# A change to a kernel

A Trainium2 kernel in Tile for eight cores. Each change is traced through the code before it is run; then its result is given, and at the end why.

## The inputs

From the reference program:

~~~python
kernel_name = 'mk_xattn_ffn_d1_seqx_r4_23e59d'
~~~

The reference program's inputs, by name, type and shape, before any split over the cores:

~~~text
x: bfloat16 [8, 256, 256]
ctx_768: bfloat16 [8, 256, 192]
L0_xattn_Wq: bfloat16 [256, 256]
L0_xattn_Wk: bfloat16 [256, 192]
L0_xattn_Wv: bfloat16 [256, 192]
L0_xattn_Wo: bfloat16 [256, 256]
L0_xattn_bo: bfloat16 [256]
L0_ffn_gw: bfloat16 [256, 32]
L0_ffn_gb: bfloat16 [32]
L0_ffn_w1: bfloat16 [32, 256, 128]
L0_ffn_b1: bfloat16 [32, 128]
L0_ffn_w3: bfloat16 [32, 256, 128]
L0_ffn_b3: bfloat16 [32, 128]
L0_ffn_w2: bfloat16 [32, 128, 256]
L0_ffn_b2: bfloat16 [32, 256]
L0_ffn_sw1: bfloat16 [256, 256]
L0_ffn_sb1: bfloat16 [256]
L0_ffn_sw3: bfloat16 [256, 256]
L0_ffn_sb3: bfloat16 [256]
L0_ffn_sw2: bfloat16 [256, 256]
L0_ffn_sb2: bfloat16 [256]
~~~

## The kernel

This version passes the check below.

~~~python
from contextlib import ExitStack
import concourse.bass as bass
from concourse import mybir
from concourse.libnrt import PhysicalAddress
from concourse.masks import make_identity
from concourse.replica_groups import get_dma_mask_from_physical, logical_to_physical_core_id
F32 = mybir.dt.float32
BF = mybir.dt.bfloat16
ALU = mybir.AluOpType
ACT = mybir.ActivationFunctionType
AX = mybir.AxisListType
MEM = bass.MemoryType
ET = mybir.EngineType
def input_shard_spec():
    ax = ("core_a", "core_b", "hbm")
    return {"x": (ax, None, None), "ctx_768": (ax, None, None)}
def kernel(tc, ins, outs):
    nc = tc.nc
    out = outs[0]
    E, NH, T, D, C, I = 32, 4, 2, 256, 192, 128
    LAG = 20
    with ExitStack() as es:
        cp = es.enter_context(tc.tile_pool(name="const", bufs=1))
        wk = es.enter_context(tc.tile_pool(name="work", bufs=2))
        sp_ = es.enter_context(tc.tile_pool(name="sp", bufs=6))
        gp = es.enter_context(tc.tile_pool(name="gp", bufs=LAG + 4))
        dram = es.enter_context(tc.tile_pool(name="dram", bufs=1, space=MEM.DRAM))
        ps = es.enter_context(tc.tile_pool(name="ps", bufs=6, space=MEM.PSUM))
        yp = es.enter_context(tc.tile_pool(name="yp", bufs=1, space=MEM.PSUM))
        x_sb = cp.tile([128, T, D], BF, name="x_sb")
        ctx_sb = cp.tile([128, T, C], BF, name="ctx_sb")
        wq_sb = cp.tile([128, 2, D], BF, name="wq_sb")
        wk_sb = cp.tile([128, 2, C], BF, name="wk_sb")
        wv_sb = cp.tile([128, 2, C], BF, name="wv_sb")
        wo_sb = cp.tile([128, 2, D], BF, name="wo_sb")
        bo_sb = cp.tile([128, D], BF, name="bo_sb")
        gb_sb = cp.tile([128, E], BF, name="gb_sb")
        gw_sb = cp.tile([128, 2, E], BF, name="gw_sb")
        bstack = cp.tile([128, I], BF, name="bstack")
        b2_sb = cp.tile([128, D], BF, name="b2_sb")
        sw1_sb = cp.tile([128, 2, D], BF, name="sw1_sb")
        sw3_sb = cp.tile([128, 2, D], BF, name="sw3_sb")
        sw2_sb = cp.tile([128, 2, D], BF, name="sw2_sb")
        w1_sb = cp.tile([128, E, 2, I], BF, name="w1_sb")
        w3_sb = cp.tile([128, E, 2, I], BF, name="w3_sb")
        w2_sb = cp.tile([128, E, D], BF, name="w2_sb")
        ident = cp.tile([128, 128], BF, name="ident")
        warm = cp.tile([128, 512], BF, name="warm")
        every = [cp.tile([128, 8, D], BF, name=f"every{t}") for t in range(T)]
        mine = [cp.tile([128, D], BF, name=f"mine{t}") for t in range(T)]
        nc.sync.dma_start(out=x_sb[:], in_=ins["x"].rearrange("b (t p) d -> p (b t) d", p=128))
        nc.scalar.dma_start(out=ctx_sb[:], in_=ins["ctx_768"].rearrange("b (p t) d -> p (b t) d", p=128))
        nc.sync.dma_start(out=wk_sb[:], in_=ins["L0_xattn_Wk"].rearrange("(p t) d -> p t d", p=128))
        nc.scalar.dma_start(out=wq_sb[:], in_=ins["L0_xattn_Wq"].rearrange("(t p) d -> p t d", p=128))
        nc.sync.dma_start(out=wv_sb[:], in_=ins["L0_xattn_Wv"].rearrange("(t p) d -> p t d", p=128))
        nc.sync.dma_start(out=wo_sb[:], in_=ins["L0_xattn_Wo"].rearrange("(t p) d -> p t d", p=128))
        nc.vector.memset(warm[:], 0.0)
        make_identity(nc, ident[:])
        epst = cp.tile([128, 1], F32, name="epst")
        nc.vector.memset(epst[:], 1e-5)
        v_sb = cp.tile([128, T, NH, 65], BF, name="v_sb")
        nc.vector.memset(v_sb[:, :, :, 64:65], 1.0)
        ones1 = cp.tile([128, 128], BF, name="ones1")
        nc.vector.memset(ones1[:], 1.0)
        nc.gpsimd.memset(bo_sb[:], 0.0)
        nc.gpsimd.memset(gb_sb[:], 0.0)
        nc.gpsimd.memset(bstack[:], 0.0)
        nc.gpsimd.memset(b2_sb[:], 0.0)
        xn = cp.tile([128, T, D], BF, name="xn")
        st = cp.tile([128, T, 6], F32, name="st")
        mv = cp.tile([128, T, 2], F32, name="mv")
        lg1 = cp.tile([128, T], F32, name="lg1")
        rs1 = cp.tile([128, T], F32, name="rs1")
        es.enter_context(tc.manual_schedule(engines={ET.PE, ET.Activation, ET.DVE, ET.Pool}))
        nc.scalar.preload_act_table_set("natural_log_exp_and_others")
        for t in range(T):
            nc.vector.bn_stats(out=st[:, t], in_=x_sb[:, t])
            nc.vector.bn_aggr(out=mv[:, t], in_=st[:, t])
            nc.scalar.activation(lg1[:, t:t + 1], mv[:, t, 1:2], ACT.Ln, bias=epst[:, 0:1], scale=1.0)
            nc.scalar.activation(rs1[:, t:t + 1], lg1[:, t:t + 1], ACT.Exp, scale=-0.5)
        cwpad = cp.tile([128, T, 128], BF, name="cwpad")
        nc.gpsimd.dma_start(out=bo_sb[0:1, :], in_=ins["L0_xattn_bo"][None, :])
        nc.gpsimd.dma_start(out=gw_sb[:], in_=ins["L0_ffn_gw"].rearrange("(p k) e -> p k e", k=2))
        nc.gpsimd.dma_start(out=gb_sb[0:1, :], in_=ins["L0_ffn_gb"][None, :])
        nc.gpsimd.dma_start(out=bstack[0:32, :], in_=ins["L0_ffn_b1"][:, :])
        nc.gpsimd.dma_start(out=bstack[32:64, :], in_=ins["L0_ffn_b3"][:, :])
        nc.gpsimd.dma_start(out=bstack[64:66, :], in_=ins["L0_ffn_sb1"].rearrange("(a i) -> a i", a=2))
        nc.gpsimd.dma_start(out=bstack[66:68, :], in_=ins["L0_ffn_sb3"].rearrange("(a i) -> a i", a=2))
        nc.gpsimd.memset(cwpad[:], 0.0)
        nc.gpsimd.memset(cwpad[:, :, 32:33], 1.0)
        nc.gpsimd.dma_start(out=b2_sb[0:32, :], in_=ins["L0_ffn_b2"][:, :])
        nc.gpsimd.dma_start(out=b2_sb[32:33, :], in_=ins["L0_ffn_sb2"][None, :])
        for t in range(T):
            nc.gpsimd.memset(every[t][:], 0.0)
        nc.sync.dma_start(out=sw1_sb[:], in_=ins["L0_ffn_sw1"].rearrange("(p k) f -> p k f", k=2))
        nc.sync.dma_start(out=sw3_sb[:], in_=ins["L0_ffn_sw3"].rearrange("(p k) f -> p k f", k=2))
        CH = 4
        for e0 in range(0, E, CH):
            sl = slice(e0, e0 + CH)
            nc.sync.dma_start(out=w1_sb[:, sl], in_=ins["L0_ffn_w1"][sl].rearrange("e (p k) i -> p e k i", k=2))
            nc.sync.dma_start(out=w3_sb[:, sl], in_=ins["L0_ffn_w3"][sl].rearrange("e (p k) i -> p e k i", k=2))
        nc.sync.dma_start(out=sw2_sb[:], in_=ins["L0_ffn_sw2"].rearrange("(j p) f -> p j f", p=128))
        for e0 in range(0, E, CH):
            sl = slice(e0, e0 + CH)
            nc.sync.dma_start(out=w2_sb[:, sl], in_=ins["L0_ffn_w2"][sl].rearrange("e i d -> i e d"))
        def bank(shape, dt=F32):
            return ps.tile(shape, dt, name="bank", tag="bank")
        y = [yp.tile([128, 512], F32, name=f"y{t}") for t in range(T)]
        def fill(n, cols=256):
            for _ in range(n):
                nc.tensor.matmul(y[0][:, 0:cols], lhsT=warm[:, 0:128], rhs=warm[:, 0:cols], start=True, stop=True)
        def copy(eng, dst, src):
            if eng == "act":
                nc.scalar.copy(dst, src)
            else:
                nc.vector.tensor_copy(dst, src)
        def tr(srcs, b=None):
            n = srcs[0].shape[-1]
            if b is None:
                b = bank([128, len(srcs), 128], BF)
            for i, s in enumerate(srcs):
                nc.tensor.transpose(b[0:n, i, :], s, ident[:])
            return b[0:n]
        def mm(o, l, r, start=True, stop=True, skip=False):
            nc.tensor.matmul(o, lhsT=l, rhs=r, start=start, stop=stop, skip_group_check=skip)
        f2 = lambda ap: ap.rearrange("p t q -> p (t q)")
        ctxT = cp.tile([96, 2, T, 128], BF, name="ctxT")
        wqT = cp.tile([128, 2, 2, 128], BF, name="wqT")
        wkT = cp.tile([96, 2, 256], BF, name="wkT")
        wvT = cp.tile([96, 2, 256], BF, name="wvT")
        woT = cp.tile([128, 2, 2, 128], BF, name="woT")
        xnT = cp.tile([128, T, 2, 128], BF, name="xnT")
        kT = cp.tile([128, 2, 256], BF, name="kT")
        biasT = cp.tile([128, 68], F32, name="biasT")
        fl = lambda tl: tl[:].rearrange("p c t q -> p (c t) q")
        inter = lambda tl: tl[:].rearrange("q c (p t) -> q c t p", t=2)
        quad = lambda b: b.rearrange("q (c t) p -> q c t p", t=2)
        qT = cp.tile([128, T, 2, 128], BF, name="qT")
        def norm1(t):
            nc.vector.tensor_scalar(out=xn[:, t], in0=x_sb[:, t], scalar1=mv[:, t, 0:1], scalar2=rs1[:, t:t + 1],
                                    op0=ALU.subtract, op1=ALU.mult)
        def tr_x(t):
            b = tr([xn[:, t, d * 128:(d + 1) * 128] for d in range(2)])
            copy("dve", xnT[:, t], b)
        def q_mm(t):
            b = bank([128, 2, 128])
            for o in range(2):
                for c in range(2):
                    mm(b[:, o], wqT[:, c, o], xnT[:, t, c], c == 0, c == 1)
            if t == 0:
                nc.vector.tensor_scalar(out=qT[:, t], in0=b[:], scalar1=0.125, scalar2=None, op0=ALU.mult)
            else:
                nc.scalar.activation(qT[:, t], b[:], ACT.Copy, scale=0.125)
        fill(10)
        bc = tr([ctx_sb[:, t, c * 96:(c + 1) * 96] for c in range(2) for t in range(T)])
        b = tr([wk_sb[:, o, c * 96:(c + 1) * 96] for c in range(2) for o in range(2)])
        copy("act", inter(wkT), quad(b))
        b = tr([wq_sb[:, o, d * 128:(d + 1) * 128] for d in range(2) for o in range(2)])
        copy("act", fl(wqT), b)
        norm1(0)
        copy("dve", fl(ctxT), bc)
        norm1(1)
        tr_x(0)
        bk = bank([128, 2, 256])
        for o in range(2):
            for c in range(2):
                mm(bk[:, o], wkT[:, c, o * 128:(o + 1) * 128], f2(ctxT[:, c]), c == 0, c == 1)
        copy("act", kT[:], bk[:])
        tr_x(1)
        q_mm(0)
        bwv = tr([wv_sb[:, o, c * 96:(c + 1) * 96] for c in range(2) for o in range(2)])
        q_mm(1)
        copy("dve", wvT[:].rearrange("q c p -> q (c p)"), bwv.rearrange("q n p -> q (n p)"))
        P_sb = cp.tile([128, T, 2, 2, 256], BF, name="P_sb")
        PT_sb = cp.tile([128, T, 2, 4, 128], BF, name="PT_sb")
        nmax = cp.tile([128, T, 2, 2], F32, name="nmax")
        half = [slice(0, 64), slice(64, 128)]
        sb_, pt_, av_, bp_ = {}, {}, {}, {}
        def scores(t):
            for hh in range(2):
                sb_[t, hh] = bank([128, 2, 256])
                for pr in range(2):
                    mm(sb_[t, hh][:, pr], qT[half[hh], t, pr], kT[half[hh], pr])
        def rowmax(t, hh):
            nc.vector.tensor_reduce(out=nmax[:, t, hh], in_=sb_[t, hh][:], axis=AX.X, op=ALU.max, negate=True)
        def exp_(t, hh):
            for pr in range(2):
                nc.scalar.activation(P_sb[:, t, hh, pr], sb_[t, hh][:, pr], ACT.Exp, bias=nmax[:, t, hh, pr:pr + 1])
        def tr_p(t, hh):
            pt_[t, hh] = tr([P_sb[:, t, hh, pr, kt * 128:(kt + 1) * 128] for pr in range(2) for kt in range(T)])
        def cp_p(t, hh):
            copy("dve", PT_sb[:, t, hh], pt_[t, hh])
        def av(t, hh):
            if hh == 0:
                av_[t] = y[1][:, 0:NH * 65].rearrange("p (h w) -> p h w", h=NH) if t == 0 else bank([128, NH, 65])
            for pr in range(2):
                for kt in range(T):
                    mm(av_[t][:, 2 * pr + hh], PT_sb[:, t, hh, 2 * pr + kt], v_sb[:, kt, 2 * pr + hh],
                       hh == 0 and kt == 0 and pr == 0, hh == 1 and kt == 1 and pr == 1, True)
        scores(0)
        scores(1)
        bv = y[1][:].rearrange("p (t d) -> p t d", t=2)
        for t in range(T):
            for c in range(2):
                mm(bv[:, t], ctxT[:, c, t], wvT[:, c], c == 0, c == 1)
        rowmax(0, 0)
        exp_(0, 0)
        rowmax(0, 1)
        exp_(0, 1)
        rowmax(1, 0)
        copy("act", v_sb[:, :, :, 0:64], bv.rearrange("p t (h w) -> p t h w", h=NH))
        fill(2)
        tr_p(0, 0)
        cp_p(0, 0)
        exp_(1, 0)
        fill(1)
        tr_p(0, 1)
        cp_p(0, 1)
        b = tr([wo_sb[:, o, d * 128:(d + 1) * 128] for d in range(2) for o in range(2)])
        copy("act", fl(woT), b)
        rowmax(1, 1)
        exp_(1, 1)
        av(0, 0)
        av(0, 1)
        tr_p(1, 0)
        o_sb = cp.tile([128, T, D], BF, name="o_sb")
        oT = cp.tile([128, 2, T, 128], BF, name="oT")
        x1 = cp.tile([128, T, D], F32, name="x1")
        xn2 = cp.tile([128, T, D], BF, name="xn2")
        xn2T = cp.tile([128, 2, T, 128], BF, name="xn2T")
        st2 = cp.tile([128, T, 6], F32, name="st2")
        mv2 = cp.tile([128, T, 2], F32, name="mv2")
        lg2 = cp.tile([128, T], F32, name="lg2")
        rs2 = cp.tile([128, T], F32, name="rs2")
        rden = cp.tile([128, T, NH], F32, name="rden")
        def norm_o(t):
            nc.vector.reciprocal(rden[:, t], av_[t][:, :, 64])
            nc.vector.tensor_tensor(out=o_sb[:, t].rearrange("p (h w) -> p h w", h=NH), in0=av_[t][:, :, 0:64],
                                    in1=rden[:, t, :, None].to_broadcast([128, NH, 64]), op=ALU.mult)
        def tr_o(t, eng, bb=None):
            b = tr([o_sb[:, t, c * 128:(c + 1) * 128] for c in range(2)], bb)
            copy(eng, oT[:, :, t], b)
        def resid(t):
            mm(bp_[t][:], ident[:], x_sb[:, t], True, False)
            mm(bp_[t][:], ones1[:], bo_sb[:], False, False)
        def proj(t):
            for c in range(2):
                mm(bp_[t][:], oT[:, c, t], f2(woT[:, c]), False, c == 1)
        def stats(t):
            nc.vector.bn_stats(out=st2[:, t], in_=bp_[t][:])
            nc.vector.bn_aggr(out=mv2[:, t], in_=st2[:, t])
        def rstd(t):
            nc.scalar.activation(lg2[:, t:t + 1], mv2[:, t, 1:2], ACT.Ln, bias=epst[:, 0:1], scale=1.0)
            nc.scalar.activation(rs2[:, t:t + 1], lg2[:, t:t + 1], ACT.Exp, scale=-0.5)
        def norm2(t):
            nc.vector.tensor_scalar(out=xn2[:, t], in0=bp_[t][:], scalar1=mv2[:, t, 0:1], scalar2=rs2[:, t:t + 1],
                                    op0=ALU.subtract, op1=ALU.mult)
        def tr2(t, eng):
            b = tr([xn2[:, t].rearrange("p (d k) -> p k d", k=2)[:, k] for k in range(2)], bp_["tr2"][:, t])
            copy(eng, xn2T[:, :, t], b)
        def gate_mm(t):
            if t == 0:
                bp_["g"] = bank([128, T, E])
            for k in range(2):
                mm(bp_["g"][:, t], xn2T[:, k, t], gw_sb[:, k], k == 0, False)
            mm(bp_["g"][:, t], ones1[:], gb_sb[:], False, True)
        xr = [f2(xn2T[:, k]) for k in range(2)]
        n = E + 2
        gt, hb, g2s = {}, {}, {}
        def weights(i):
            if i < 2:
                return ([sw1_sb[:, k, i * 128:(i + 1) * 128] for k in range(2)],
                        [sw3_sb[:, k, i * 128:(i + 1) * 128] for k in range(2)])
            return [w1_sb[:, i - 2, k] for k in range(2)], [w3_sb[:, i - 2, k] for k in range(2)]
        def stage1_mm(i, t=None):
            if i not in hb:
                if i < 2:
                    hb[i] = y[i][:].rearrange("p (j c) -> p j c", j=2)
                else:
                    hb[i] = bank([128, 2, 256])
            cs = slice(0, 256) if t is None else slice(t * 128, (t + 1) * 128)
            for j, w in enumerate(weights(i)):
                for k in range(2):
                    mm(hb[i][:, j, cs], w[k], xr[k][:, cs], k == 0, k == 1)
        def stage1_el(i):
            bc1, bc3 = (64 + i, 66 + i) if i < 2 else (i - 2, 30 + i)
            h = hb.pop(i)
            s = sp_.tile([128, 256], BF, name="s")
            nc.scalar.activation(s[:], h[:, 0], ACT.Silu, bias=biasT[:, bc1:bc1 + 1])
            g = gp.tile([128, 256], BF, name="g")
            nc.vector.scalar_tensor_tensor(out=g[:], in0=h[:, 1], scalar=biasT[:, bc3:bc3 + 1], in1=s[:],
                                           op0=ALU.add, op1=ALU.mult)
            gt[i] = g
        g2p = es.enter_context(tc.tile_pool(name="g2p", bufs=1))
        cwT = cp.tile([128, T, 128], BF, name="cwT")
        cwb = [cp.tile([128, 8, T * 128], BF, name=f"cwb{i}") for i in range(4)]
        def gated(i):
            g = gt.pop(i)
            if i >= 2:
                g2 = g2p.tile([128, 256], BF, name=f"g2_{i}")
                eng = nc.gpsimd if i % 4 == 3 else nc.vector
                eng.tensor_tensor(out=g2[:], in0=g[:], in1=cwb[(i - 2) // 8][:, (i - 2) % 8], op=ALU.mult)
                g = g2
            g2s[i] = g
        def stage2(i, t, last):
            w2 = sw2_sb[:, i] if i < 2 else w2_sb[:, i - 2]
            mm(y[t][:, 0:256], g2s[i][:, t * 128:(t + 1) * 128], w2, False, last, True)
        norm_o(0)
        bp_[0] = bank([128, D])
        resid(0)
        cp_p(1, 0)
        fill(1)
        tr_o(0, "act")
        tr_p(1, 1)
        cp_p(1, 1)
        bias_b = tr([bstack[:]])
        bo1 = bank([128, 2, 128], BF)
        bp_[1] = bank([128, D])
        proj(0)
        resid(1)
        stats(0)
        rstd(0)
        av(1, 0)
        av(1, 1)
        norm_o(1)
        norm2(0)
        fill(2)
        tr_o(1, "act", bo1)
        fill(1)
        bp_["tr2"] = bank([128, T, 2, 128], BF)
        tr2(0, "act")
        nc.scalar.copy(x1[:, 0], bp_[0][:])
        proj(1)
        stats(1)
        rstd(1)
        copy("dve", biasT[:, None, :], bias_b[:, :, 0:68])
        for i in range(2):
            stage1_mm(i, 0)
        gate_mm(0)
        for i in range(2, 5):
            stage1_mm(i, 0)
        norm2(1)
        tr2(1, "dve")
        nc.scalar.copy(x1[:, 1], bp_[1][:])
        gate_mm(1)
        for i in range(5):
            stage1_mm(i, 1)
        G = T * 8
        mx = wk.tile([128, T], F32, name="mx")
        ls = wk.tile([128, T, E], F32, name="ls")
        pe_ = wk.tile([128, T, E], F32, name="pe_")
        sm = wk.tile([128, T], F32, name="sm")
        rsm = wk.tile([128, T], F32, name="rsm")
        pmx = wk.tile([128, G, 2], F32, name="pmx")
        pmn = wk.tile([128, G, 2], F32, name="pmn")
        prs = wk.tile([128, G, 3], F32, name="prs")
        gs = wk.tile([128, T, 8], F32, name="gs")
        g8 = wk.tile([128, T, 8], F32, name="g8")
        keep = wk.tile([128, T, 8], F32, name="keep")
        msk = wk.tile([128, T, E], F32, name="msk")
        mskn = wk.tile([128, T, E], F32, name="mskn")
        e8 = wk.tile([128, T, 8], F32, name="e8")
        V = nc.vector
        lgs = bp_["g"]
        V.tensor_reduce(out=mx[:], in_=lgs[:], axis=AX.X, op=ALU.max)
        V.tensor_tensor(out=ls[:], in0=lgs[:], in1=mx[:, :, None].to_broadcast([128, T, E]), op=ALU.subtract)
        nc.scalar.activation(pe_[:], ls[:], ACT.Exp)
        nc.scalar.preload_act_table_set("silu_and_others")
        s4 = pe_[:].rearrange("p t (g j two) -> p (t g) j two", j=2, two=2)
        V.tensor_tensor(out=pmx[:], in0=s4[:, :, :, 0], in1=s4[:, :, :, 1], op=ALU.max)
        V.tensor_tensor(out=pmn[:], in0=s4[:, :, :, 0], in1=s4[:, :, :, 1], op=ALU.min)
        V.tensor_tensor(out=prs[:, :, 2], in0=pmx[:, :, 0], in1=pmx[:, :, 1], op=ALU.add)
        V.tensor_tensor(out=prs[:, :, 0:2], in0=pmx[:], in1=pmn[:], op=ALU.add)
        V.tensor_reduce(out=sm[:], in_=pe_[:], axis=AX.X, op=ALU.add)
        V.tensor_reduce(out=gs[:].rearrange("p t g -> p (t g)"), in_=prs[:], axis=AX.X, op=ALU.max)
        V.reciprocal(rsm[:], sm[:])
        for t in range(T):
            V.max(out=g8[:, t], in_=gs[:, t])
        V.tensor_tensor(out=keep[:], in0=gs[:], in1=g8[:, :, 3:4].to_broadcast([128, T, 8]), op=ALU.is_ge)
        V.tensor_tensor(out=msk[:].rearrange("p t (g j) -> p (t g) j", j=4),
                        in0=pe_[:].rearrange("p t (g j) -> p (t g) j", j=4),
                        in1=keep[:].rearrange("p t g -> p (t g)")[:, :, None].to_broadcast([128, G, 4]),
                        op=ALU.mult)
        for i in range(5, 8):
            stage1_mm(i)
        stage1_el(0)
        for t in range(T):
            V.max(out=e8[:, t], in_=msk[:, t])
        V.tensor_tensor(out=mskn[:], in0=msk[:], in1=rsm[:, :, None].to_broadcast([128, T, E]), op=ALU.mult)
        stage1_el(1)
        stage1_mm(8)
        for t in range(T):
            V.scalar_tensor_tensor(out=cwpad[:, t, 0:E], in0=msk[:, t], scalar=e8[:, t, 3:4], in1=mskn[:, t],
                                   op0=ALU.is_ge, op1=ALU.mult)
        stage1_el(2)
        stage1_mm(9)
        for i in range(3, 7):
            stage1_el(i)
        cw_d = dram.tile([E, T * 128], BF, name="cw_d")
        b = tr([cwpad[:, t] for t in range(T)])
        copy("act", cwT[:], b)
        nc.gpsimd.dma_start(out=cw_d[:], in_=cwT[0:E].rearrange("p t q -> p (t q)"))
        for q in range(4):
            nc.gpsimd.dma_start(out=cwb[q][:].rearrange("p e q -> p (e q)"),
                                in_=cw_d[8 * q:8 * q + 8, :].rearrange("e q -> (e q)")[None, :].to_broadcast([128, 8 * 256]))
        i, ne = 7, 10
        gd = 0
        s0 = 0
        def gate_next(k):
            nonlocal gd
            for _ in range(k):
                if gd < n:
                    gated(gd)
                    gd += 1
        for e in range(i, n):
            if ne < n:
                stage1_mm(ne)
                ne += 1
            if e == LAG - 4:
                for t in range(T):
                    mm(y[t][:, 0:256], cwT[:, t], b2_sb[:], True, False, True)
            if e >= LAG:
                gate_next(2)
            stage1_el(e)
            while s0 < gd - 2:
                stage2(s0, 0, False)
                s0 += 1
        gate_next(n)
        y1 = 0
        while s0 < n:
            stage2(s0, 0, s0 == n - 1)
            s0 += 1
            if y1 < 6:
                stage2(y1, 1, False)
                y1 += 1
        while y1 < n:
            stage2(y1, 1, y1 == n - 1)
            y1 += 1
        cc = es.enter_context(tc.collective(replica_groups=[list(range(8))],
                                            shared_outs=[e[:] for e in every], sems=2))
        outv = out.rearrange("r (t p) d -> t p r d", p=128)
        for t in range(T):
            nc.vector.tensor_tensor(out=mine[t][:], in0=y[t][:, 0:256], in1=x1[:, t], op=ALU.add)
            nc.scalar.dma_start(out=outv[t][:, 0], in_=mine[t][:])
            recv = cc.sems[t]
            for arm in tc.SwitchCoreId([ET.Pool], n=128):
                me = arm.logical % 8
                base = arm.logical - me
                root = logical_to_physical_core_id(base, arm.node_id_4)
                if me:
                    pa = PhysicalAddress.from_phys(root, node_id=arm.node_id_4)
                    cc.remote_dma(every[t][:, me], mine[t][:], remote_sem=recv, pid=pa.pnc, routing_id=pa.rid,
                                  dma_engine_mask=get_dma_mask_from_physical(arm.pa.phys, root))
                else:
                    tot = 0
                    for r in range(1, 8):
                        ph = logical_to_physical_core_id(base + r, arm.node_id_4)
                        tot += bin(get_dma_mask_from_physical(ph, root)).count("1")
                    cc.wait_entry_barrier(synchronizes=[every[t][:]])
                    cc.wait_inc(recv, tot, acquire=[every[t][:]])
            nc.sync.dma_start(out=outv[t][:, 1:8], in_=every[t][:, 1:8])
~~~

## The check

Each version is built for the chip and then run in the instruction-level simulator with its race detector on. The run must end, and the outputs must be finite and agree with the reference within bounds. A version can fail by a data race, a semaphore race, a deadlock, NaN or inf, wrong values, a read of memory that it has not written, or a refusal by the build. The simulator fills memory that was never written with NaN and refuses most reads of bytes that still belong to an earlier tile. Tile gives a tile its slot at its first write; tiles of one tag take their slots in the order in which the code first writes them, while other ready work may be reordered; a deadlock over slots is found when the kernel is built. The race detector takes semaphore waits and drains, with what follows from them, as order. Queue order serves between TensorE's matmuls and transposes, except in the row-tile case below; on another engine it does not order a compute instruction's write after an earlier compute instruction's read, whatever the distance. It also counts as data races, when nothing orders them, two engines on one PSUM bank and 32-partition quadrant, reads included; two matmuls from different row tiles of one tiling mode into one bank and quadrant; and two Pool instructions in which different Q7 cores both read or both write the same 16 partitions, the cores being counted from each operand's start partition. A wait on an engine's compute instruction covers its earlier compute instructions. Most reads of SBUF or PSUM bytes last written under another tensor's name are refused, padding included.

## Change 1, to the kernel above

~~~diff
--- before.py
+++ after.py
@@ -18,7 +18,7 @@
     nc = tc.nc
     out = outs[0]
     E, NH, T, D, C, I = 32, 4, 2, 256, 192, 128
-    LAG = 20
+    LAG = 26
     with ExitStack() as es:
         cp = es.enter_context(tc.tile_pool(name="const", bufs=1))
         wk = es.enter_context(tc.tile_pool(name="work", bufs=2))
@@ -161,6 +161,8 @@
         copy("dve", fl(ctxT), bc)
         norm1(1)
         tr_x(0)
+        bwv = tr([wv_sb[:, o, c * 96:(c + 1) * 96] for c in range(2) for o in range(2)])
+        copy("dve", wvT[:].rearrange("q c p -> q (c p)"), bwv.rearrange("q n p -> q (n p)"))
         bk = bank([128, 2, 256])
         for o in range(2):
             for c in range(2):
@@ -168,9 +170,12 @@
         copy("act", kT[:], bk[:])
         tr_x(1)
         q_mm(0)
-        bwv = tr([wv_sb[:, o, c * 96:(c + 1) * 96] for c in range(2) for o in range(2)])
+        bv = y[1][:].rearrange("p (t d) -> p t d", t=2)
+        for t in range(T):
+            for c in range(2):
+                mm(bv[:, t], ctxT[:, c, t], wvT[:, c], c == 0, c == 1)
+        copy("act", v_sb[:, :, :, 0:64], bv.rearrange("p t (h w) -> p t h w", h=NH))
         q_mm(1)
-        copy("dve", wvT[:].rearrange("q c p -> q (c p)"), bwv.rearrange("q n p -> q (n p)"))
         P_sb = cp.tile([128, T, 2, 2, 256], BF, name="P_sb")
         PT_sb = cp.tile([128, T, 2, 4, 128], BF, name="PT_sb")
         nmax = cp.tile([128, T, 2, 2], F32, name="nmax")
@@ -181,15 +186,16 @@
                 sb_[t, hh] = bank([128, 2, 256])
                 for pr in range(2):
                     mm(sb_[t, hh][:, pr], qT[half[hh], t, pr], kT[half[hh], pr])
-        def rowmax(t, hh):
-            nc.vector.tensor_reduce(out=nmax[:, t, hh], in_=sb_[t, hh][:], axis=AX.X, op=ALU.max, negate=True)
+        def rowmax(t, hh, prs=None):
+            sl = slice(0, 2) if prs is None else slice(prs, prs + 1)
+            nc.vector.tensor_reduce(out=nmax[:, t, hh, sl], in_=sb_[t, hh][:, sl], axis=AX.X, op=ALU.max, negate=True)
         def exp_(t, hh):
             for pr in range(2):
                 nc.scalar.activation(P_sb[:, t, hh, pr], sb_[t, hh][:, pr], ACT.Exp, bias=nmax[:, t, hh, pr:pr + 1])
         def tr_p(t, hh):
             pt_[t, hh] = tr([P_sb[:, t, hh, pr, kt * 128:(kt + 1) * 128] for pr in range(2) for kt in range(T)])
-        def cp_p(t, hh):
-            copy("dve", PT_sb[:, t, hh], pt_[t, hh])
+        def cp_p(t, hh, eng="dve"):
+            copy(eng, PT_sb[:, t, hh], pt_[t, hh])
         def av(t, hh):
             if hh == 0:
                 av_[t] = y[1][:, 0:NH * 65].rearrange("p (h w) -> p h w", h=NH) if t == 0 else bank([128, NH, 65])
@@ -198,27 +204,23 @@
                     mm(av_[t][:, 2 * pr + hh], PT_sb[:, t, hh, 2 * pr + kt], v_sb[:, kt, 2 * pr + hh],
                        hh == 0 and kt == 0 and pr == 0, hh == 1 and kt == 1 and pr == 1, True)
         scores(0)
+        b = tr([wo_sb[:, o, d * 128:(d + 1) * 128] for d in range(2) for o in range(2)])
+        copy("act", fl(woT), b)
         scores(1)
-        bv = y[1][:].rearrange("p (t d) -> p t d", t=2)
-        for t in range(T):
-            for c in range(2):
-                mm(bv[:, t], ctxT[:, c, t], wvT[:, c], c == 0, c == 1)
         rowmax(0, 0)
         exp_(0, 0)
         rowmax(0, 1)
         exp_(0, 1)
         rowmax(1, 0)
-        copy("act", v_sb[:, :, :, 0:64], bv.rearrange("p t (h w) -> p t h w", h=NH))
+        exp_(1, 0)
         fill(2)
         tr_p(0, 0)
         cp_p(0, 0)
-        exp_(1, 0)
+        rowmax(1, 1, 0)
         fill(1)
         tr_p(0, 1)
         cp_p(0, 1)
-        b = tr([wo_sb[:, o, d * 128:(d + 1) * 128] for d in range(2) for o in range(2)])
-        copy("act", fl(woT), b)
-        rowmax(1, 1)
+        rowmax(1, 1, 1)
         exp_(1, 1)
         av(0, 0)
         av(0, 1)
@@ -233,8 +235,9 @@
         lg2 = cp.tile([128, T], F32, name="lg2")
         rs2 = cp.tile([128, T], F32, name="rs2")
         rden = cp.tile([128, T, NH], F32, name="rden")
-        def norm_o(t):
-            nc.vector.reciprocal(rden[:, t], av_[t][:, :, 64])
+        def norm_o(t, rec=True):
+            if rec:
+                nc.vector.reciprocal(rden[:, t], av_[t][:, :, 64])
             nc.vector.tensor_tensor(out=o_sb[:, t].rearrange("p (h w) -> p h w", h=NH), in0=av_[t][:, :, 0:64],
                                     in1=rden[:, t, :, None].to_broadcast([128, NH, 64]), op=ALU.mult)
         def tr_o(t, eng, bb=None):
@@ -308,31 +311,31 @@
         norm_o(0)
         bp_[0] = bank([128, D])
         resid(0)
-        cp_p(1, 0)
-        fill(1)
+        cp_p(1, 0, "act")
+        tr_p(1, 1)
         tr_o(0, "act")
-        tr_p(1, 1)
         cp_p(1, 1)
         bias_b = tr([bstack[:]])
         bo1 = bank([128, 2, 128], BF)
         bp_[1] = bank([128, D])
+        resid(1)
+        av(1, 0)
         proj(0)
-        resid(1)
+        av(1, 1)
+        nc.vector.reciprocal(rden[:, 1], av_[1][:, :, 64])
         stats(0)
         rstd(0)
-        av(1, 0)
-        av(1, 1)
-        norm_o(1)
+        norm_o(1, False)
         norm2(0)
-        fill(2)
+        fill(3)
         tr_o(1, "act", bo1)
+        bp_["tr2"] = bank([128, T, 2, 128], BF)
         fill(1)
-        bp_["tr2"] = bank([128, T, 2, 128], BF)
-        tr2(0, "act")
-        nc.scalar.copy(x1[:, 0], bp_[0][:])
         proj(1)
         stats(1)
+        tr2(0, "act")
         rstd(1)
+        nc.scalar.preload_act_table_set("silu_and_others")
         copy("dve", biasT[:, None, :], bias_b[:, :, 0:68])
         for i in range(2):
             stage1_mm(i, 0)
@@ -341,7 +344,8 @@
             stage1_mm(i, 0)
         norm2(1)
         tr2(1, "dve")
-        nc.scalar.copy(x1[:, 1], bp_[1][:])
+        for t in range(T):
+            nc.scalar.copy(x1[:, t], bp_[t][:])
         gate_mm(1)
         for i in range(5):
             stage1_mm(i, 1)
@@ -364,38 +368,48 @@
         lgs = bp_["g"]
         V.tensor_reduce(out=mx[:], in_=lgs[:], axis=AX.X, op=ALU.max)
         V.tensor_tensor(out=ls[:], in0=lgs[:], in1=mx[:, :, None].to_broadcast([128, T, E]), op=ALU.subtract)
-        nc.scalar.activation(pe_[:], ls[:], ACT.Exp)
-        nc.scalar.preload_act_table_set("silu_and_others")
+        th = wk.tile([128, T, E], F32, name="th")
+        dn = wk.tile([128, T, E], F32, name="dn")
+        nc.scalar.activation(th[:], ls[:], ACT.Tanh, scale=0.5)
+        V.tensor_scalar(out=dn[:], in0=th[:], scalar1=-1.0, scalar2=1.0, op0=ALU.mult, op1=ALU.add)
+        V.reciprocal(dn[:], dn[:])
+        V.scalar_tensor_tensor(out=pe_[:], in0=th[:], scalar=1.0, in1=dn[:], op0=ALU.add, op1=ALU.mult)
         s4 = pe_[:].rearrange("p t (g j two) -> p (t g) j two", j=2, two=2)
         V.tensor_tensor(out=pmx[:], in0=s4[:, :, :, 0], in1=s4[:, :, :, 1], op=ALU.max)
         V.tensor_tensor(out=pmn[:], in0=s4[:, :, :, 0], in1=s4[:, :, :, 1], op=ALU.min)
+        for i in range(5, 8):
+            stage1_mm(i)
+        stage1_el(0)
         V.tensor_tensor(out=prs[:, :, 2], in0=pmx[:, :, 0], in1=pmx[:, :, 1], op=ALU.add)
         V.tensor_tensor(out=prs[:, :, 0:2], in0=pmx[:], in1=pmn[:], op=ALU.add)
         V.tensor_reduce(out=sm[:], in_=pe_[:], axis=AX.X, op=ALU.add)
         V.tensor_reduce(out=gs[:].rearrange("p t g -> p (t g)"), in_=prs[:], axis=AX.X, op=ALU.max)
         V.reciprocal(rsm[:], sm[:])
+        stage1_el(1)
         for t in range(T):
             V.max(out=g8[:, t], in_=gs[:, t])
         V.tensor_tensor(out=keep[:], in0=gs[:], in1=g8[:, :, 3:4].to_broadcast([128, T, 8]), op=ALU.is_ge)
+        stage1_el(2)
+        stage1_mm(8)
         V.tensor_tensor(out=msk[:].rearrange("p t (g j) -> p (t g) j", j=4),
                         in0=pe_[:].rearrange("p t (g j) -> p (t g) j", j=4),
                         in1=keep[:].rearrange("p t g -> p (t g)")[:, :, None].to_broadcast([128, G, 4]),
                         op=ALU.mult)
-        for i in range(5, 8):
-            stage1_mm(i)
-        stage1_el(0)
+        stage1_el(3)
+        stage1_mm(9)
         for t in range(T):
             V.max(out=e8[:, t], in_=msk[:, t])
         V.tensor_tensor(out=mskn[:], in0=msk[:], in1=rsm[:, :, None].to_broadcast([128, T, E]), op=ALU.mult)
-        stage1_el(1)
-        stage1_mm(8)
         for t in range(T):
             V.scalar_tensor_tensor(out=cwpad[:, t, 0:E], in0=msk[:, t], scalar=e8[:, t, 3:4], in1=mskn[:, t],
                                    op0=ALU.is_ge, op1=ALU.mult)
-        stage1_el(2)
-        stage1_mm(9)
-        for i in range(3, 7):
-            stage1_el(i)
+        stage1_el(4)
+        stage1_mm(10)
+        stage1_el(5)
+        stage1_mm(11)
+        stage1_el(6)
+        stage1_mm(12)
+        stage1_el(7)
         cw_d = dram.tile([E, T * 128], BF, name="cw_d")
         b = tr([cwpad[:, t] for t in range(T)])
         copy("act", cwT[:], b)
@@ -403,7 +417,7 @@
         for q in range(4):
             nc.gpsimd.dma_start(out=cwb[q][:].rearrange("p e q -> p (e q)"),
                                 in_=cw_d[8 * q:8 * q + 8, :].rearrange("e q -> (e q)")[None, :].to_broadcast([128, 8 * 256]))
-        i, ne = 7, 10
+        i, ne = 8, 13
         gd = 0
         s0 = 0
         def gate_next(k):
~~~

### Trace

**Step 1. Hunks in order.**
- `LAG` 20→26: `gp` bufs 24→30; shifts the `LAG - 4` and `LAG` trips.
- `bwv` (tag `bank`) and the `wvT` copy move ahead of `bk`.
- `bv` in `y[1]` and the `v_sb` copy move between `q_mm(0)` and `q_mm(1)`.
- `rowmax` gains a pair slice; `cp_p` gains an engine.
- The `wo` transposes move between the two `scores`; `exp_(1, 0)` moves up; `rowmax(1, 1)` is split.
- `norm_o` can skip the reciprocal.
- Middle: `resid(1)`, `av(1, *)`, `proj(0)`, `tr2(0)` and fills are reordered; the silu preload moves up.
- The `x1[:, 0]` copy moves after `tr2(1)`.
- The gate uses Tanh with new tiles `th`, `dn`; stage-1 work is interleaved; `i, ne = 8, 13`.

**Step 2. SBUF space.** `gp` grows by 6 × 512 = 3072 bytes per partition; `th` and `dn` add 2 × 2 × 256 = 1024. The large tiles (w1/w3/w2 49152, `cwb` 16384, `g2p` 16384, `every` 8192, P and PT 8192) with the rest come to about 155 KiB, well under the roughly 208 KiB usable.

**Step 3. Early banks.** Six `bank` slots; call the tiles B1.. in first-write order: B1 ctx, B2 wk, B3 wq, B4 `tr_x(0)`, B5 `bwv`, B6 `bk`, B7 `tr_x(1)`, B8 and B9 the q products, B10 and B11 `scores(0)`, B12 wo, B13 and B14 `scores(1)`. B7 needs one release: B1 goes with `copy("dve", fl(ctxT), bc)`, which needs only earlier PE work. B10–B14 are five live, and B15 (`tr_p(0, 0)`) the sixth. B16 takes a slot from B12, freed by the `woT` copy on ACT, or B10, freed by `exp_(0, 0)`. Neither waits on B16.

**Step 4. `y[1]` and `v_sb`.** Each `bv` half ends its two-matmul group before the next half starts; the second `start` clears bits, not data, as the Trainium skill's PSUM page states. `wvT` is copied by DVE earlier, after `bwv`. The reader `copy("act", v_sb[:, :, :, 0:64], ...)` precedes `av(0, 0)`, so Tile orders that rewrite of `y[1]` after the read. Column 64 still comes from the memset. Every `v_sb` byte that `av` reads has a writer.

**Step 5. Split rowmax.** For `prs=0`, `sl = slice(0, 1)`: input [128,1,256], output [128,1]. `rowmax(1, 1, 1)` writes the other column before `exp_(1, 1)` reads both biases. The later tile `prs` is shadowed by the parameter inside `rowmax`. Does a partial call leave `nmax` unwritten? No: the three other (t, hh) entries use the full slice, and this one gets both calls.

**Step 6. Middle banks.** B17 `tr_p(1,0)`, B18 `bp_[0]`, B19 `tr_p(1,1)`, B20 `tr_o(0)`, B21 `bias_b`, B22 `bp_[1]`, B23 `av_[1]`, B24 `bo1`, B25 `tr2`, B26 gate. `cp_p(1, 0, "act")` follows `exp_(1, 1)` on ACT and needs only B17, so B17 goes. B19 goes on DVE with `cp_p(1, 1)` and B20 on ACT. At B23 only B18, B21 and B22 must remain besides it. `bo1` is created early, but first written in `tr_o(1)`, after B23.

`av(1, 0)` starts B23's bank and writes heads 0 and 2. `proj(0)` writes B18, another bank. `av(1, 1)` then finds clear bits at heads 1 and 3 for its first writes. `nc.vector.reciprocal(rden[:, 1], ...)` follows all of that, and `norm_o(1, False)` reads that same `rden`. `resid(1)` starts B22 alone, and `proj(1)` adds to it. No group's bits are cleared early.

**Step 7. Delayed `x1` copies.** Before `tr2(1)`, PE writes B26 and then `stage1_mm(2..4, 0)` as B27, B28, B29. Held at B29: B18 (awaits `x1`), B22, B25 (awaits `tr2(1)` on PE), B26, B27, B28. That is six, so B29 is a seventh. Does it lock? B18 needs only `nc.scalar.copy(x1[:, 0], bp_[0][:])`. On ACT the instructions ahead are the `tr2(0)` copy, `rstd(1)` and the preload; the `tr2(1)` copy is on DVE. `rstd(1)` needs `stats(1)`, fed by `proj(1)`, which PE issued before B26. The DVE reader `norm2(0)` of B18 is earlier too. So B18 frees without B29.

B21's release, the `biasT` copy on DVE, sits after `stats(1)` and ahead of `norm2(1)`, and so does not need B29 either. The earlier code already let `stage1_mm(8)` wait for a slot from the later-written `stage1_el(2)`: banks 2–7 filled all six. A release later in the text is therefore not itself a cycle.

**Step 8. Bank sharing.** `norm2(1)` on DVE and `x1[:, 1]` on ACT both read B22. Tile serialises same-bank pairs of two engines; `norm2(1)` comes first, waiting only for `rstd(1)`. The ACT copy from B25 is likewise ordered before PE's `tr2(1)`. `y[0]` and `y[1]` are rewritten by `stage1_mm` after the fills and `norm_o(0)`'s reads.

**Step 9. Tanh gate.** `ls` ≤ 0, so `th` lies in [-1, 0], `dn = 1 - th` in [1, 2], and `pe_ = (th + 1)/dn` equals exp(ls). No zero divisor. Cancellation in `th + 1` costs about 6e-8 absolute, against a maximum of 1: immaterial for the leading experts unless logits spread beyond about 15. Is Tanh in the silu set? The Trainium skill does not say; its ScalarE page says a compiler pass normally puts a load before each activation that needs one. The preload follows the last Ln/Exp, `rstd(1)`. `th` and `dn` are written before their reads, in SBUF, fp32.

**Step 10. Stage-1 banks.** `stage1_mm(5..7)` follows `ls`, which frees B26; banks 2–7 make six. `stage1_el(2)` frees one for `stage1_mm(8)`, el 3 for mm 9, and so on to el 6 for mm 12. Then 7–12 are held; `stage1_el(7)` frees one for the `cwpad` transpose. At e = 8, `stage1_mm(13)` takes the slot released by `copy("act", cwT[:], b)`. At e = 9, mm 14 takes el 8's; at e = 28, mm 33 is last. No index is skipped: el 0–7 are explicit, 8–33 in the loop.

**Step 11. `gp` and final accumulation.** At e = 22, the `b2` product starts `y[t]` after el 0 and el 1 read it. At e = 26, `gate_next(2)` pops 0 and 1, whose tiles stay alive, and el 26 makes 27 live of 30. At e = 27, gates 2 and 3 free two: 26 live. At e = 33, `gd` is 16 and `s0` reaches 14. `gate_next(n)` finishes at 34; stage 2 runs 14–33, and `y1` covers 0–33, with `last` at 33. Slots and sums are complete.

**Step 12. Weighing.** No removed order was carrying data alone, and each new name has an earlier writer. The riskiest new access is B29's first write with seven tiles wanting six slots; the ACT copy of `x1[:, 0]`, which depends on nothing behind B29, closes it. Second is the Tanh rewrite, algebraically equal to Exp. The forecast is a pass.

Verdict before the run: it passes the check (chance of passing: 85 in 100).

### Result

The version passed the check.

## Why change 1 passed

A near version deadlocked:

~~~text
concourse.bass_interp.DeadlockException: Deadlock detected!
Tile bank_595 (needed by I-596, InstMatmult from kernel.py::122) is waiting for a slot of tag 'bank' (without tag= or offset=, a tile's tag is its name) of pool 'ps' (bufs=6); all of that tag's slots are held by bank_522, bank_540, bank_552, bank_562, bank_576, bank_585.
If the tiles on a line above must be live at the same time, raise bufs= for their tag or give some of them another tag.
Core 0, ins I-597, InstMatmult from kernel.py::122 deadlocked waiting for instruction I-596, InstMatmult from kernel.py::122 to start in instruction I-597
[cut]
~~~

From that version to this one:

~~~diff
--- before.py
+++ after.py
@@ -387,10 +387,9 @@
         V.reciprocal(rsm[:], sm[:])
         stage1_el(1)
-        stage1_mm(8)
         for t in range(T):
             V.max(out=g8[:, t], in_=gs[:, t])
         V.tensor_tensor(out=keep[:], in0=gs[:], in1=g8[:, :, 3:4].to_broadcast([128, T, 8]), op=ALU.is_ge)
         stage1_el(2)
-        stage1_mm(9)
+        stage1_mm(8)
         V.tensor_tensor(out=msk[:].rearrange("p t (g j) -> p (t g) j", j=4),
                         in0=pe_[:].rearrange("p t (g j) -> p (t g) j", j=4),
@@ -398,5 +397,5 @@
                         op=ALU.mult)
         stage1_el(3)
-        stage1_mm(10)
+        stage1_mm(9)
         for t in range(T):
             V.max(out=e8[:, t], in_=msk[:, t])
@@ -406,8 +405,10 @@
                                    op0=ALU.is_ge, op1=ALU.mult)
         stage1_el(4)
+        stage1_mm(10)
+        stage1_el(5)
         stage1_mm(11)
-        stage1_el(5)
+        stage1_el(6)
         stage1_mm(12)
-        stage1_el(6)
+        stage1_el(7)
         cw_d = dram.tile([E, T * 128], BF, name="cw_d")
         b = tr([cwpad[:, t] for t in range(T)])
@@ -417,5 +418,5 @@
             nc.gpsimd.dma_start(out=cwb[q][:].rearrange("p e q -> p (e q)"),
                                 in_=cw_d[8 * q:8 * q + 8, :].rearrange("e q -> (e q)")[None, :].to_broadcast([128, 8 * 256]))
-        i, ne = 7, 13
+        i, ne = 8, 13
         gd = 0
         s0 = 0
~~~

The near version breaks at the `cwpad` transpose. `stage1_mm(12)` leaves stage-1 banks 7 to 12 in the pool, six tiles for `bufs=6`, unless one is released first. Here `stage1_el(7)` stands before `b = tr([cwpad[:, t] for t in range(T)])`. It releases bank 7, so 8 to 12 are held and `b` is the sixth.

The near version ends at `stage1_el(6)` and sets `i, ne = 7, 13`, so bank 7 is read only inside the loop. ACT runs in code order under `manual_schedule`, and `copy("act", cwT[:], b)` stands ahead of the Silu of `stage1_el(7)`. The transpose waits for a slot, the copy waits for the transpose, and the Silu, which with the DVE operation after it must run before the slot is freed, waits behind the copy.

The message fits: `bank_595` waits and six tiles hold the tag. kernel.py::122 counts to the `nc.tensor.transpose` line; the six holders are likely banks 7 to 12. The rule, six slots of tag `bank`, comes from the message and the code. In the kernel before the change only 7, 8 and 9 were held at this transpose. A `stage1_mm(8)` ahead of `stage1_el(2)` also stood there and passed, so that position is not the cause.

The trace in hindsight. The forecast was right. Step 10 decided it: "Then 7–12 are held; `stage1_el(7)` frees one for the `cwpad` transpose" recounts correctly, though it does not name the ACT copy that would stand ahead of that release.

Step 12 ranks the risk wrongly in "The riskiest new access is B29's first write": the near run breaks at the `cwpad` transpose. B29 does have a free path, the `x1[:, 0]` copy.

Step 2 is false in "about 155 KiB": the printed tiles add up to 151668 bytes, about 148 KiB before padding, still below the limit.

The result settles step 9's doubt for the check: the Tanh form gave values within bounds in the simulator. The chip was not run.

To carry over. When stage-1 matmuls are issued further ahead of a transpose that shares their PSUM tag, count the tiles held at the transpose's first write. If all slots are taken, check whether the release that frees one sits, on its in-order engine, behind the copy that reads that transpose.
